# Deformable attention, an MLP and full self-attention over a feature map

A Trainium2 kernel in raw Bass, and a series of changes to it. Each change is traced through the code, then its result is given.

The kernel runs a deformable attention block, an MLP and a second, full attention over two images, with each engine's program written as its own block. Counting semaphores such as sc_ready, pr_ready and oo_saved carry the order between engines. In the last attention pe computes a unit of scores into two of PSUM banks 0 to 3, dve takes the negated maximum, act the exponential, pe transposes it through banks 4 and 5, and act and dve split it into PTH and PTL. pe then weighs V3 into banks 6 and 7, act scales the result by the reciprocal of the sum, and Pool adds its three parts into RES. The loops make 8 passes over 16 unrolled units, with two buffers for most stages and with scores running up to three units ahead.

## The inputs

The reference program's inputs, by name, type and shape:

~~~text
x: float32 [2, 256, 32, 32]
L0_conv_bn1_g: float32 [256]
L0_conv_bn1_b: float32 [256]
L0_conv_bn2_g: float32 [256]
L0_conv_bn2_b: float32 [256]
L0_conv_qw: float32 [8, 32, 32]
L0_conv_kw: float32 [8, 32, 32]
L0_conv_vw: float32 [8, 32, 32]
L0_conv_out_w: float32 [256, 256]
L0_conv_out_b: float32 [256]
L0_conv_off_dw_w: float32 [32, 1, 6, 6]
L0_conv_off_dw_b: float32 [32]
L0_conv_off_pw_w: float32 [2, 32]
L0_conv_cpb_w1: float32 [2, 64]
L0_conv_cpb_b1: float32 [64]
L0_conv_cpb_w2: float32 [64, 64]
L0_conv_cpb_b2: float32 [64]
L0_conv_cpb_w3: float32 [64, 1]
L0_conv_cpb_b3: float32 [1]
L0_conv_mlp_w1: float32 [1024, 256]
L0_conv_mlp_b1: float32 [1024]
L0_conv_mlp_w2: float32 [256, 1024]
L0_conv_mlp_b2: float32 [256]
L1_conv_W_qkv: float32 [256, 768]
L1_conv_b_qkv: float32 [768]
L1_conv_W_out: float32 [256, 256]
L1_conv_b_out: float32 [256]
~~~

## The kernel

This version passes the check below. Parts that the changes do not touch are left out, as marked.

~~~python
import concourse.bass as bass
from concourse import mybir
from contextlib import ExitStack
import numpy as np
P = 128
B, C, H, W = 2, 256, 32, 32
N = H * W
CT = C // P
T = B * CT
NH, D = 8, 32
G = B * NH
HP = P // D
KD = 8
J = KD * KD
FT = 4 * C // P
TAPS, STRIDE = 6, 4
PADW, PADR = W + 2, 36
CH = 64
HALF = N // 2
NK = N // P
BN_INV = 1.0 / float(np.sqrt(np.float32(1.0 + 1e-5)))
SCALE = D ** -0.5
CHUNKS, STEPS = 8, 64
PARTS_S = [0, 0, 1, 1, 0, 2]
PARTS_W = [0, 1, 0, 1, 2, 0]
NR = len(PARTS_S)
ROWS = 4 * NR + 3
RING = 4
AHEAD2 = 3
AHEAD1 = AHEAD2 + RING
LOG_MAX = 1.5
Q_STACK, K_STACK = [0, 0, 1, 1], [0, 1, 0, 1]
PSCALE = 2.0 ** 12
UNITS = 2 * NK
VEC = {}
# ... lines 36 to 41 left out
NVEC = _at
def build(nc, d, out):
    fp32, bf16, fp16, fp32r = mybir.dt.float32, mybir.dt.bfloat16, mybir.dt.float16, mybir.dt.float32r
    i32 = mybir.dt.int32
    ALU, ACT, AX = mybir.AluOpType, mybir.ActivationFunctionType, mybir.AxisListType
    ctx = ExitStack()
    with ctx:
        def sb(name, shape, dt=fp32):
            return ctx.enter_context(nc.sbuf_tensor(name, shape, dt))
        def sem(name):
            return ctx.enter_context(nc.semaphore(name))
        def dram(name, shape, dt):
            return nc.dram_tensor(name, shape, dt, kind="Internal").ap()
# ... lines 55 to 63 left out
        X = sb("X", [P, T, N])
        XN = sb("XN", [P, T, N])
# ... lines 66 to 95 left out
        BT = sb("BT", [P, G, HALF])
# ... lines 97 to 106 left out
        h2l = [big[:, 3, 256 * i:256 * (i + 1)].bitcast(fp16) for i in range(RING)]
        smax, ssum, srec = ([sb(f"{n}{i}", [P, NK]) for i in range(2)] for n in ("smax", "ssum", "srec"))
        pos = BT[0:2 * G, 0:4, :].rearrange("p a b -> p (a b)")
        pp = BT[0:2 * G, 4:8, :].rearrange("p a b -> p (a b)")
# ... lines 111 to 119 left out
        ps = ctx.enter_context(nc.psum_tensor("ps", [P, 8 * 512], fp32))
        def bank(i, n=1):
            return ps[:, 512 * i:512 * (i + n)]
        z1 = [bank(i) for i in (0, 1, 5, 6)]
        z2 = [bank(i) for i in (2, 3)]
        def v(name, i=0, n=1):
            a = VEC[name][0] + i
            return vec[:, a:a + n]
        ld_vec, ld_bd, ld_w1, ld_late = (sem(x) for x in ("ld_vec", "ld_bd", "ld_w1", "ld_late"))
        ld_x = [sem(f"ld_x{b}") for b in range(B)]
        cleared = sem("cleared")
        dve_chain = sem("dve_chain")
        scales_ready, xn_ready, q_ready, q_saved = (sem(x) for x in ("scales_ready", "xn_ready", "q_ready", "q_saved"))
        xT_ready, xT_saved, conv_ready, gelu_ready = (sem(x) for x in ("xT_ready", "xT_saved", "conv_ready", "gelu_ready"))
        pwl_ready, pw_ready, off_ready, gxy_ready = (sem(x) for x in ("pwl_ready", "pw_ready", "off_ready", "gxy_ready"))
        grid_out, grid_in, w1p_ready, w1_out, w1_in = (sem(x) for x in ("grid_out", "grid_in", "w1p_ready", "w1_out", "w1_in"))
        pn_ready, ln_ready, sparts_ready, s_out, s_in = (sem(x) for x in ("pn_ready", "ln_ready", "sparts_ready", "s_out", "s_in"))
        ws_ready, kv_ready, kv_saved, k_ready, v_ready, k_saved, v_saved = (
            sem(x) for x in ("ws_ready", "kv_ready", "kv_saved", "k_ready", "v_ready", "k_saved", "v_saved"))
        abs_ready, hat_ready = sem("abs_ready"), sem("hat_ready")
        q_copied, qk_ready = sem("q_copied"), sem("qk_ready")
        mv_ready, z1_ready, h1h_ready, h1l_ready, z2_ready, h2_ready, h2h_ready = (
            sem(x) for x in ("mv_ready", "z1_ready", "h1h_ready", "h1l_ready", "z2_ready", "h2_ready", "h2h_ready"))
        h2l_pool, h2l_dve, bias_ready, bias_saved = (sem(x) for x in ("h2l_pool", "h2l_dve", "bias_ready", "bias_saved"))
        bound_in, bound_ready, w2s_ready, w2sT_ready, w2_ready = (
            sem(x) for x in ("bound_in", "bound_ready", "w2s_ready", "w2sT_ready", "w2_ready"))
        shifted, exped, normed, aT_ready, aT_saved, o_ready, o_saved = (
            sem(x) for x in ("shifted", "exped", "normed", "aT_ready", "aT_saved", "o_ready", "o_saved"))
        y_ready, x1_ready, xn2_ready, hid_ready, hid_saved, m_ready, x2_ready = (
            sem(x) for x in ("y_ready", "x1_ready", "xn2_ready", "hid_ready", "hid_saved", "m_ready", "x2_ready"))
        p_ready, f_hi, f_lo = (sem(x) for x in ("p_ready", "f_hi", "f_lo"))
        parts_out = [sem("parts_out0"), sem("parts_out1")]
        rec_done, qw_scaled = sem("rec_done"), sem("qw_scaled")
        vv_ready, vv_saved = sem("vv_ready"), sem("vv_saved")
        st_in = [sem("st_in0"), sem("st_in1")]
        sc_ready, mx_ready, pr_ready, pT_ready, pTh_ready, pTl_ready, oo_ready, oo_saved = (
            sem(x) for x in ("sc_ready", "mx_ready", "pr_ready", "pT_ready", "pTh_ready", "pTl_ready", "oo_ready", "oo_saved"))
        v_split, o_sum, o_done = sem("v_split"), sem("o_sum"), sem("o_done")
        rT_ready, rT_saved, fin_ready, fin_saved, stored = (
            sem(x) for x in ("rT_ready", "rT_saved", "fin_ready", "fin_saved", "stored"))
        V = big[:, 0:4, :].rearrange("p a b -> p (a b)").rearrange("p (j n d) -> p j n d", j=NK, n=G)
        V3 = BT[:, 0:12, :].rearrange("p a b -> p (a b)").bitcast(bf16).rearrange("p (j n a d) -> p j n a d", j=NK, n=G, a=3)
        VR = big[:, 4:8, :].rearrange("p a b -> p (a b)").rearrange("p (j n d) -> p j n d", j=NK, n=G)
        RES = big[:, 4:8, :].rearrange("p a b -> p (a b)").rearrange("p (i n d) -> p i n d", i=NK, n=G)
        rT = XN
        PR = [big[:, 8, :], big[:, 9, :]]
        PTH = [big[:, 10, HALF * i:HALF * (i + 1)].bitcast(fp16) for i in range(2)]
        PTL = [big[:, 11, HALF * i:HALF * (i + 1)].bitcast(fp16) for i in range(2)]
        part = [[BT[:, 4 * i + 2 * a:4 * i + 2 * a + 2, :].rearrange("p a b -> p (a b)").bitcast(fp32r) for a in range(2)]
                for i in range(2)]
        QS = [h1h[:, 2 * i:2 * i + 2, :].rearrange("p a b -> p (a b)") for i in range(2)]
        KS = [h1l[:, 2 * i:2 * i + 2, :].rearrange("p a b -> p (a b)") for i in range(2)]
        O3 = [BT[:, 12, 96 * i:96 * (i + 1)] for i in range(2)]
        OS = [BT[:, 13, 32 * i:32 * (i + 1)] for i in range(2)]
        aneg = [sb(f"aneg{i}", [P, 1]) for i in range(2)]
        asum = [sb(f"asum{i}", [P, 1]) for i in range(4)]
        arec = [sb(f"arec{i}", [P, 1]) for i in range(2)]
        out_v = out.rearrange("b (c p) n -> p b c n", p=P)
        x_v = d["x"].rearrange("b (c p) n -> p b c n", p=P)
        block = ctx.enter_context(nc.Block())
        @block.sync
        def _(sp):
            sp.dma_start(vec[:, :], d["vecs"]).then_inc(ld_vec, 16)
            for b in range(B):
# ... lines 184 to 223 left out
            sp.dma_start(gb[:, :, :].rearrange("p a b -> p (a b)"),
                         grid_d.rearrange("a b -> (a b)").partition_broadcast(P)).then_inc(grid_in, 16)
            sp.wait_ge(ws_ready, NK)
            sp.wait_ge(q_copied, T)
            for dst, src, n in ((outw, "out_wT", CT), (m1, "m1T", CT), (m2, "m2T", FT), (wqkv, "wqkv", CT), (wout, "wout", CT)):
                sp.dma_start(dst[:, :, :], d[src].rearrange("(t p) n -> p t n", p=P)).then_inc(ld_late, 16)
            sp.dma_start(bv[:, :, :], d["bv"].partition_broadcast(P)).then_inc(ld_late, 16)
            for n in range(2 * T):
                which, t = n // T, n % T
# ... lines 233 to 236 left out
            def load_head(i, n):
                for r in range(HP):
                    sp.dma_start(QS[i][D * r:D * (r + 1), :].bitcast(fp32), q_d[Q_STACK[r], bass.ds(n * D, D), :]).then_inc(st_in[i], 16)
                    sp.dma_start(KS[i][D * r:D * (r + 1), :].bitcast(fp32), k_d[K_STACK[r], bass.ds(n * D, D), :]).then_inc(st_in[i], 16)
# ... lines 241 to 244 left out
            with sp.Fori(0, G // 2 - 1) as k:
                sp.wait_ge(sc_ready, UNITS * k + NK)
                load_head(0, 2 * k + 2)
                sp.wait_ge(sc_ready, UNITS * k + 2 * NK)
                load_head(1, 2 * k + 3)
            sp.wait_ge(sc_ready, UNITS * (G // 2 - 1) + NK)
            sp.sem_inc(st_in[0], 16 * 2 * HP)
            for n in range(T):
# ... lines 253 to 258 left out
        def _(pool):
            for m in (qw[:, :, :], kw[:, :, :], vw[:, :, :], w2T[:, :], w2bd[:, :], wl1[:, :],
                      qpad[:, :, :], pwl[:, :, :, :], sy[:, :, :, :]):
                pool.memset(m, 0.0).then_inc(cleared, 1)
            pool.wait_ge(ld_vec, 64)
            for g in range(G + 1):
                pool.tensor_copy(sx[:, g, :, :], v("one_rows").unsqueeze(2).to_broadcast((P, CHUNKS, W))).then_inc(cleared, 1)
            def spread(i, g, jj):
                shape = (P, H, W)
                pool.tensor_tensor(mv[i][:, :].rearrange("p (a b) -> p a b", a=H),
                                   sx[:, g, jj, :].unsqueeze(1).to_broadcast(shape),
                                   sy[:, g, jj, :].unsqueeze(2).to_broadcast(shape), ALU.add).then_inc(mv_ready, 1)
            pool.wait_ge(q_saved, 2 * T)
            pool.wait_ge(xT_ready, 2 * T)
            for t in range(T):
                row = PADR * t + 1
                pool.tensor_copy(XN[:, t, :].rearrange("p (a b) -> p a b", b=W), qpad[:, row:row + H, 1:1 + W]).then_inc(q_copied, 1)
            pool.wait_ge(s_in, 16 * 4 * NR)
            def low2(m):
                if m % RING != RING - 1:
                    pool.tensor_tensor(h2l[m % RING], h2[m % RING], h2h[m % RING], ALU.subtract).then_inc(h2l_pool, 1)
            spread(0, 0, 0)
            spread(1, 0, 1)
            for m in range(AHEAD2):
                pool.wait_ge(h2h_ready, m + 1)
                low2(m)
            with pool.Fori(0, G) as g:
                for m in range(AHEAD2, STEPS + AHEAD2):
                    if m % RING != RING - 1:
                        pool.wait_ge(h2h_ready, STEPS * g + m + 1)
                        low2(m)
                    if m % 8 == 5:
                        c = m // 8 + 2
                        pool.wait_ge(z1_ready, STEPS * g + 8 * (c - 1))
                        spread(c % 2, g + c // CHUNKS, c % CHUNKS)
            pool.wait_ge(ld_late, 16 * 6)
            pool.tensor_scalar(wqkv[:, :, 0:C], wqkv[:, :, 0:C], SCALE, None, ALU.mult).then_inc(qw_scaled, 1)
            pool.tensor_scalar(v("bq", 0, CT), v("bq", 0, CT), SCALE, None, ALU.mult).then_inc(qw_scaled, 1)
            pool.wait_ge(v_split, 1)
            pool.sem_inc(o_done, 2)
            with pool.Fori(0, G // 2) as k:
                for i in range(UNITS):
                    pool.wait_ge(oo_saved, UNITS * k + i + 3)
                    pool.tensor_tensor(OS[i % 2], O3[i % 2][:, 0:D], O3[i % 2][:, D:2 * D], ALU.add).then_inc(o_sum, 1)
                    pool.wait_ge(o_sum, UNITS * k + i + 1)
                    pool.tensor_tensor(RES[:, i % NK, 2 * k + i // NK, :], OS[i % 2], O3[i % 2][:, 2 * D:3 * D], ALU.add).then_inc(o_done, 1)
        @block.scalar
        def _(act):
            act.dma_start(w1s[:, :], d["cw1"]).then_inc(ld_w1, 16)
            act.wait_ge(scales_ready, 1)
            for t in range(T):
                act.wait_ge(ld_x[t // CT], 16)
                act.activation(XN[:, t, :], X[:, t, :], ACT.Identity, scale=sc[:, t % CT:t % CT + 1],
                               bias=v("bn1_b", t % CT)).then_inc(xn_ready, 1)
            for r in range(2 * T):
                act.wait_ge(xT_ready, r + 1)
                act.activation(xnT[:, r // 2, HALF * (r % 2):HALF * (r % 2 + 1)], bank(r), ACT.Identity).then_inc(xT_saved, 1)
            act.wait_ge(conv_ready, 1)
            act.activation(gel[:, :, :], conv[:, :, :], ACT.Gelu, bias=v("dw_b")).then_inc(gelu_ready, 1)
            act.wait_ge(pw_ready, 1)
            act.activation(off[:, :], ps[0:2 * G, 0:J], ACT.Tanh).then_inc(off_ready, 1)
            act.wait_ge(pn_ready, 1)
            act.activation(pp, pp, ACT.Ln, bias=1.0).then_inc(ln_ready, 1)
            act.wait_ge(pn_ready, 2)
            act.activation(pn, pn, ACT.Ln, bias=1.0).then_inc(ln_ready, 1)
            act.wait_ge(grid_in, 16)
            for i in range(NK + 1):
                dst, src, pixel = (hx[:, :], gb[:, 0, :], v("px")) if i == 0 else (wsm[:, i - 1, :], gb[:, 1, :], v("py", i - 1))
                act.activation(dst, src, ACT.Abs, scale=-1.0, bias=pixel).then_inc(abs_ready, 1)
                act.wait_ge(abs_ready, i + 1)
                act.activation(dst, dst, ACT.Relu, scale=-1.0, bias=1.0).then_inc(hat_ready, 1)
            act.wait_ge(kv_ready, 1)
            act.activation(kvs[:, :, :], bank(1)[:, 0:T * J].rearrange("p (t j) -> p t j", t=T), ACT.Identity).then_inc(kv_saved, 1)
            act.wait_ge(k_ready, 1)
            act.activation(ks[:, :, :], bank(2)[:, 0:T * J].rearrange("p (t j) -> p t j", t=T), ACT.Identity,
                           scale=SCALE).then_inc(k_saved, 1)
            act.wait_ge(v_ready, 1)
            act.activation(vs[:, :, :], bank(3).rearrange("p (t o) -> p t o", t=T), ACT.Identity).then_inc(v_saved, 1)
            def high1(m):
                act.activation(h1h[:, m % RING, :], z1[m % RING], ACT.Relu).then_inc(h1h_ready, 1)
            def relu2(m):
                act.activation(h2[m % RING], z2[m % 2], ACT.Relu, bias=cs[:, 9:10]).then_inc(h2_ready, 1)
            for m in range(RING):
                act.wait_ge(z1_ready, m + 1)
# ... lines 343 to 355 left out
            for g in range(G + 2):
                if g < G:
                    act.wait_ge(shifted, g + 1)
                    act.activation(prob[g % 4], prob[g % 4], ACT.Exp).then_inc(exped, 1)
                if g >= 2:
                    e = g - 2
# ... lines 362 to 367 left out
            for n in range(T):
                for ct in range(CT):
                    b, hf = n // 2, n % 2
                    act.wait_ge(x1_ready, CT * n + ct + 1)
                    act.activation(XN[:, CT * b + ct, HALF * hf:HALF * (hf + 1)], X[:, CT * b + ct, HALF * hf:HALF * (hf + 1)],
                                   ACT.Identity, scale=sc[:, CT + ct:CT + ct + 1], bias=v("bn2_b", ct)).then_inc(xn2_ready, 1)
            for n in range(T):
                for f in range(FT):
                    act.wait_ge(hid_ready, FT * n + f + 1)
                    act.activation(hm[:, f, :], bank(f % 4), ACT.Gelu, bias=v("mlp_b1", f)).then_inc(hid_saved, 1)
            act.wait_ge(qw_scaled, 2)
            for n in range(2 * T):
                which, t = n // T, n % T
                i = n % 2
                act.wait_ge(p_ready, n + 1)
                if n >= 2:
                    act.wait_ge(f_lo, n - 1)
                    act.wait_ge(parts_out[i], 32 * (n // 2))
                act.activation(part[i][0], bank(2 * i, 2), ACT.Identity, bias=v(("bq", "bk")[which], t % CT)).then_inc(f_hi, 1)
            def exps(u):
                act.activation(PR[u % 2], bank(2 * (u % 2), 2), ACT.Exp, bias=aneg[u % 2][:, :],
                               accum_out=asum[u % 4][:, :]).then_inc(pr_ready, 1)
            def highT(u, hf):
                act.activation(PTH[u % 2][:, HALF * hf:HALF * (hf + 1)], bank(4 + hf), ACT.Copy, scale=PSCALE).then_inc(pTh_ready, 1)
            act.wait_ge(v_split, 1)
            act.sem_inc(oo_saved, 2)
            for u in range(2):
                act.wait_ge(mx_ready, u + 1)
                exps(u)
            for hf in range(2):
                act.wait_ge(pT_ready, hf + 1)
                highT(0, hf)
            with act.Fori(0, G // 2) as k:
                for i in range(UNITS):
                    act.wait_ge(mx_ready, UNITS * k + i + 3)
                    exps(i + 2)
                    for hf in range(2):
                        act.wait_ge(pT_ready, 2 * (UNITS * k + i + 1) + hf + 1)
                        highT(i + 1, hf)
                    act.wait_ge(oo_ready, UNITS * k + i + 1)
                    act.wait_ge(rec_done, UNITS * k + i + 1)
                    act.wait_ge(o_done, UNITS * k + i + 1)
                    act.activation(O3[i % 2], bank(6 + i % 2)[:, 0:3 * D], ACT.Copy, scale=arec[i % 2][:, :]).then_inc(oo_saved, 1)
            for n in range(2 * T):
                act.wait_ge(rT_ready, n + 1)
                act.activation(rT[:, n // 2, HALF * (n % 2):HALF * (n % 2 + 1)], bank(n % 4), ACT.Identity).then_inc(rT_saved, 1)
        @block.vector
        def _(dve):
            chain = [0]
            def link(ins):
                chain[0] += 1
                ins.then_inc(dve_chain, 1)
                dve.wait_ge(dve_chain, chain[0])
            dve.wait_ge(ld_vec, 64)
            dve.tensor_scalar(sc[:, 0:CT], v("bn1_g", 0, CT), BN_INV, None, ALU.mult).then_inc(scales_ready, 1)
            dve.tensor_scalar(sc[:, CT:2 * CT], v("bn2_g", 0, CT), BN_INV, None, ALU.mult)
            dve.wait_ge(ld_w1, 16)
            link(dve.tensor_copy(w1p[:, 0, :], w1s[:, :]))
# ... lines 426 to 428 left out
            dve.wait_ge(ld_bd, 16 * (3 * HP + 4))
            link(dve.tensor_scalar(w2h[:, :], w2bd[:, :], -1.0, None, ALU.mult))
            link(dve.tensor_tensor(w2l[:, :], w2bd[:, :], w2h[:, :].bitcast(fp32), ALU.max))
            link(dve.tensor_scalar(cs[:, 0:2], v("cw1T", 0, 2), -1.0, None, ALU.mult))
            link(dve.tensor_tensor(cs[:, 0:2], cs[:, 0:2], v("cw1T", 0, 2), ALU.max))
            link(dve.tensor_tensor(cs[:, 2:3], cs[:, 0:1], cs[:, 1:2], ALU.add))
            link(dve.tensor_scalar(cs[:, 3:4], v("cb1"), -1.0, None, ALU.mult))
            link(dve.tensor_tensor(cs[:, 3:4], cs[:, 3:4], v("cb1"), ALU.max))
            link(dve.scalar_tensor_tensor(cs[:, 4:5], cs[:, 2:3], LOG_MAX, cs[:, 3:4], ALU.mult, ALU.add))
            dve.sem_inc(bound_in, 1)
            link(dve.tensor_scalar(cs[:, 5:6], v("cb2"), -1.0, None, ALU.mult))
            link(dve.tensor_tensor(cs[:, 5:6], cs[:, 5:6], v("cb2"), ALU.max))
            link(dve.tensor_scalar(cs[:, 6:7], v("cw3"), -1.0, None, ALU.mult))
            link(dve.tensor_tensor(cs[:, 6:7], cs[:, 6:7], v("cw3"), ALU.max))
            dve.wait_ge(bound_ready, 1)
            link(dve.tensor_tensor(cs[:, 7:8], bank(0)[:, 0:1], cs[:, 5:6], ALU.add))
            link(dve.tensor_tensor(cs[:, 7:8], cs[:, 7:8], cs[:, 6:7], ALU.mult))
            link(dve.tensor_scalar(cs[:, 7:8], cs[:, 7:8], 2.0 ** -40, None, ALU.max))
            link(dve.tensor_scalar(cs[:, 7:8].bitcast(i32), cs[:, 7:8].bitcast(i32), 0x7F800000, None, ALU.bitwise_and))
# ... lines 448 to 490 left out
            link(dve.tensor_tensor(pos.rearrange(r3, j=J), gridq[:, :].unsqueeze(1).to_broadcast(shape),
                                   npos[:, :].unsqueeze(2).to_broadcast(shape), ALU.subtract))
            dve.tensor_scalar(pp, pos, 0.0, None, ALU.max).then_inc(pn_ready, 1)
            dve.tensor_scalar(pn, pos, -1.0, 0.0, ALU.mult, ALU.max).then_inc(pn_ready, 1)
            dve.wait_ge(ln_ready, 2)
            link(dve.tensor_tensor(s3, pp, pn, ALU.subtract))
# ... lines 497 to 501 left out
            for k in range(NK):
                dve.wait_ge(hat_ready, k + 2)
                dve.tensor_tensor(wsm[:, k, :], wsm[:, k, :], hx[:, :], ALU.mult).then_inc(ws_ready, 1)
            def low1(m):
                dve.scalar_tensor_tensor(h1l[:, m % RING, :], z1[m % RING], 0.0, h1h[:, m % RING, :].bitcast(fp32),
                                         ALU.max, ALU.subtract).then_inc(h1l_ready, 1)
            def high2(m):
                dve.tensor_copy(h2h[m % RING], h2[m % RING]).then_inc(h2h_ready, 1)
# ... lines 510 to 532 left out
            def normalise(e):
                pr = prob[e % 4].rearrange("p (i j) -> p i j", j=J)
                dve.wait_ge(exped, e + 1)
                link(dve.tensor_reduce(ssum[e % 2][:, :], pr, AX.X, ALU.add))
                link(dve.reciprocal(srec[e % 2][:, :], ssum[e % 2][:, :]))
                dve.tensor_tensor(pr, pr, srec[e % 2][:, :].unsqueeze(2).to_broadcast(shape), ALU.mult).then_inc(normed, 1)
            for g in range(G):
                sim = bank(g % 2).rearrange("p (i j) -> p i j", j=J)
                dve.wait_ge(qk_ready, g + 1)
                link(dve.tensor_reduce(smax[g % 2][:, :], sim, AX.X, ALU.max))
                link(dve.tensor_scalar(smax[g % 2][:, :], smax[g % 2][:, :], v("cb3"), None, ALU.add))
                if g >= 4:
                    dve.wait_ge(aT_ready, g - 3)
# ... lines 546 to 557 left out
            for n in range(T):
                b, hf = n // 2, n % 2
                for ct in range(CT):
                    r = CT * n + ct
                    xs = X[:, CT * b + ct, HALF * hf:HALF * (hf + 1)]
                    dve.wait_ge(m_ready, r + 1)
                    dve.wait_ge(xn2_ready, r + 1)
                    dve.scalar_tensor_tensor(xs, bank(4 + r % 4), v("mlp_b2", ct), xs, ALU.add, ALU.add).then_inc(x2_ready, 1)
            for n in range(2 * NK):
                b, jt = n // NK, n % NK
                dve.wait_ge(vv_ready, n + 1)
                dve.tensor_tensor(V[:, jt, NH * b:NH * (b + 1), :], bank(4 + n % 4)[:, 0:C].rearrange("p (n d) -> p n d", d=D),
                                  bv[:, :, :], ALU.add).then_inc(vv_saved, 1)
            dve.wait_ge(qw_scaled, 2)
            for n in range(2 * T):
                which, t = n // T, n % T
                i = n % 2
                dve.wait_ge(f_hi, n + 1)
                dve.scalar_tensor_tensor(part[i][1], bank(2 * i, 2), v(("bq", "bk")[which], t % CT), part[i][0].bitcast(fp32),
                                         ALU.add, ALU.subtract).then_inc(f_lo, 1)
            for i in range(2):
                dve.wait_ge(parts_out[i], 32 * T)
            dve.wait_ge(vv_saved, 2 * NK)
            link(dve.tensor_scalar(VR, V, 1.0 / PSCALE, None, ALU.mult))
            link(dve.tensor_copy(V3[:, :, :, 0, :], VR))
            link(dve.tensor_tensor(VR, VR, V3[:, :, :, 0, :], ALU.subtract))
            link(dve.tensor_copy(V3[:, :, :, 1, :], VR))
            link(dve.tensor_tensor(V3[:, :, :, 2, :], VR, V3[:, :, :, 1, :], ALU.subtract))
            dve.sem_inc(v_split, 1)
            def maxes(u):
                dve.tensor_reduce(aneg[u % 2][:, :], bank(2 * (u % 2), 2), AX.X, ALU.max, negate=True).then_inc(mx_ready, 1)
            def lowT(u, hf):
                half = slice(HALF * hf, HALF * (hf + 1))
                dve.scalar_tensor_tensor(PTL[u % 2][:, half], bank(4 + hf), PSCALE, PTH[u % 2][:, half],
                                         ALU.mult, ALU.subtract).then_inc(pTl_ready, 1)
            for u in range(3):
                dve.wait_ge(sc_ready, u + 1)
                if u == 2:
                    dve.wait_ge(pr_ready, 1)
                maxes(u)
            for hf in range(2):
                dve.wait_ge(pTh_ready, hf + 1)
                lowT(0, hf)
            with dve.Fori(0, G // 2) as k:
                for i in range(UNITS):
                    dve.wait_ge(sc_ready, UNITS * k + i + 4)
                    dve.wait_ge(pr_ready, UNITS * k + i + 2)
                    maxes(i + 3)
                    dve.wait_ge(oo_saved, UNITS * k + i + 1)
                    dve.reciprocal(arec[i % 2][:, :], asum[i % 4][:, :]).then_inc(rec_done, 1)
                    for hf in range(2):
                        dve.wait_ge(pTh_ready, 2 * (UNITS * k + i + 1) + hf + 1)
                        lowT(i + 1, hf)
            for n in range(2 * T):
                b, ct, hf = n // 4, n // 2 % 2, n % 2
                xs = X[:, CT * b + ct, HALF * hf:HALF * (hf + 1)]
                dve.wait_ge(fin_ready, n + 1)
                dve.scalar_tensor_tensor(xs, bank(4 + n % 4), v("b_out", ct), xs, ALU.add, ALU.add).then_inc(fin_saved, 1)
        @block.tensor
        def _(pe):
            pe.wait_ge(bound_in, 1)
            pe.matmul(bank(0)[:, 0:1], w2l[:, :].bitcast(fp32), cs[:, 4:5], start=True, stop=True).then_inc(bound_ready, 1)
            pe.wait_ge(w2s_ready, 1)
            pe.wait_ge(ld_vec, 64)
            pe.transpose(bank(0)[:, 0:P], w2T[:, :], ident[:, :]).then_inc(w2sT_ready, 1)
            pe.wait_ge(w2_ready, 1)
            for t in range(T):
                pe.wait_ge(xn_ready, t + 1)
                for hf in range(2):
                    pe.matmul(bank(2 * t + hf), qw[:, t % CT, :], XN[:, t, HALF * hf:HALF * (hf + 1)],
                              start=True, stop=True).then_inc(q_ready, 1)
            pe.wait_ge(ld_vec, 64)
            for r in range(2 * T):
# ... lines 631 to 660 left out
            def layer1(m, g):
                c, q, hf = m // 8, m % 8 // 2, m % 2
                if m % 8 == 0:
                    pe.wait_ge(mv_ready, CHUNKS * g + c + 1)
                pe.matmul(z1[m % RING], wl1[32 * q:32 * q + ROWS, :], mv[c % 2][32 * q:32 * q + ROWS, HALF * hf:HALF * (hf + 1)],
                          start=True, stop=True).then_inc(z1_ready, 1)
            def layer2(m, g):
                pe.wait_ge(h1l_ready, STEPS * g + m + 1)
                pe.matmul(z2[m % 2], w2h[:, :], h1h[:, m % RING, :], start=True, stop=False)
                pe.matmul(z2[m % 2], w2h[:, :], h1l[:, m % RING, :], start=False, stop=False)
                pe.matmul(z2[m % 2], w2l[:, :], h1h[:, m % RING, :], start=False, stop=True).then_inc(z2_ready, 1)
            def layer3(m, g):
                c, q, hf = m // 8, m % 8 // 2, m % 2
                if m % RING == RING - 1:
                    pe.wait_ge(h2l_dve, STEPS // RING * g + (m + 1) // RING)
                else:
                    pe.wait_ge(h2l_pool, (STEPS - STEPS // RING) * g + m + 1 - (m + 1) // RING)
                a = P - 1 - (J * hf + 8 * q + c)
                pe.matmul(bank(4), w3s[:, a:a + P], h2h[m % RING], start=(m == 0), stop=False)
                return pe.matmul(bank(4), w3s[:, a:a + P], h2l[m % RING], start=False, stop=(m == STEPS - 1))
# ... lines 681 to 698 left out
            def sims(g):
                t, h = g // HP, g % HP
                if g >= 2:
                    pe.wait_ge(shifted, g - 1)
                for i in range(4):
                    pe.matmul(bank(g % 2)[:, P * i:P * (i + 1)], BT[:, g, P * i:P * (i + 1)], ident[:, :],
                              start=(i == 0), stop=False, skip_group_check=True)
                for i in range(NK):
                    c = P * (i % 4) + J * (i // 4)
                    last = pe.matmul(bank(g % 2)[:, c:c + J], XN[D * h:D * (h + 1), t, P * i:P * (i + 1)],
                                     ks[D * h:D * (h + 1), t, :], start=False, stop=True, skip_group_check=True)
                last.then_inc(qk_ready, 1)
# ... lines 711 to 717 left out
            for g in range(G):
# ... lines 719 to 732 left out
                if h == HP - 1:
                    last.then_inc(o_ready, 1)
            pe.wait_ge(ld_late, 16 * 6)
            pe.wait_ge(o_saved, T)
            for n in range(T):
# ... lines 738 to 767 left out
            pe.wait_ge(x2_ready, 2 * T)
            wv = wqkv[:, :, :].rearrange("p t (k n) -> p t k n", k=3)
            for n in range(2 * NK):
                b, jt = n // NK, n % NK
                if n >= 4:
                    pe.wait_ge(vv_saved, n - 3)
                for kt in range(CT):
                    last = pe.matmul(bank(4 + n % 4)[:, 0:C], X[:, CT * b + kt, P * jt:P * (jt + 1)], wv[:, kt, 2, :],
                                     start=(kt == 0), stop=(kt == CT - 1))
                last.then_inc(vv_ready, 1)
            pe.wait_ge(qw_scaled, 2)
            for n in range(2 * T):
                which, t = n // T, n % T
                b, mt = t // CT, t % CT
                if n >= 2:
                    pe.wait_ge(f_lo, n - 1)
                for hf in range(2):
                    for kt in range(CT):
                        last = pe.matmul(bank(2 * (n % 2) + hf), wv[:, kt, which, P * mt:P * (mt + 1)],
                                         X[:, CT * b + kt, HALF * hf:HALF * (hf + 1)], start=(kt == 0), stop=(kt == CT - 1))
                last.then_inc(p_ready, 1)
            def scores(u):
                i, it = u // NK % 2, u % NK
                for jh in range(2):
                    last = pe.matmul(bank(2 * (u % 2) + jh), QS[i][:, P * it:P * (it + 1)], KS[i][:, HALF * jh:HALF * (jh + 1)],
                                     start=True, stop=True)
                last.then_inc(sc_ready, 1)
            def turn(u, hf):
                for i in range(4):
                    jt = 4 * hf + i
                    last = pe.transpose(bank(4 + hf)[:, P * i:P * (i + 1)], PR[u % 2][:, P * jt:P * (jt + 1)], ident[:, :])
                last.then_inc(pT_ready, 1)
            def weigh(u, k):
                for jt in range(NK):
                    for pT in (PTH, PTL):
                        last = pe.matmul(bank(6 + u % 2)[:, 0:3 * D], pT[u % 2][:, P * jt:P * (jt + 1)],
                                         V3[:, jt, 2 * k + u // NK, :, :].rearrange("p a d -> p (a d)"),
                                         start=(jt == 0 and pT is PTH), stop=(jt == NK - 1 and pT is PTL))
                last.then_inc(oo_ready, 1)
            pe.wait_ge(v_split, 1)
            pe.wait_ge(f_lo, 2 * T)
            pe.wait_ge(st_in[0], 16 * 2 * HP)
            scores(0)
            scores(1)
            pe.wait_ge(pr_ready, 1)
            scores(2)
            turn(0, 0)
            turn(0, 1)
            with pe.Fori(0, G // 2) as k:
                for i in range(UNITS):
                    if i + 3 == NK:
                        pe.wait_ge(st_in[1], 16 * 2 * HP * (k + 1))
                    if i + 3 == UNITS:
                        pe.wait_ge(st_in[0], 16 * 2 * HP * (k + 2))
                    pe.wait_ge(pr_ready, UNITS * k + i + 2)
                    scores(i + 3)
                    for hf in range(2):
                        pe.wait_ge(pTh_ready, 2 * (UNITS * k + i) + hf + 1)
                        pe.wait_ge(pTl_ready, 2 * (UNITS * k + i) + hf + 1)
                        turn(i + 1, hf)
                    pe.wait_ge(oo_saved, UNITS * k + i + 1)
                    weigh(i, k)
            pe.wait_ge(o_done, UNITS * (G // 2) + 2)
            pe.wait_ge(pTl_ready, 2 * (UNITS * (G // 2) + 1))
            for n in range(2 * T):
                t, hf = n // 2, n % 2
# ... lines 834 to 850 left out
def kernel(**inputs):
# ... lines 852 to 857 left out
    def col(x):
        return x.reshape(-1, P).T
    def rep(x, n):
        return _np.tile(x, (n, 1))
# ... lines 862 to 875 left out
    arrays = {
        "x": a["x"].reshape(B, C, N), "vecs": vecs, "ident": _np.eye(P, dtype=_np.float32),
        "gridj": _np.concatenate([_np.tile(j % KD, (G, 1)), _np.tile(j // KD, (G, 1))]).astype(_np.float32),
        "gridq": _np.tile(gq, (2 * G, 1)),
# ... lines 880 to 886 left out
    d = {k: nc.dram_tensor("in_" + k, v.shape, _mybir.dt.from_np(v.dtype), kind="ExternalInput").ap() for k, v in arrays.items()}
    out = nc.dram_tensor("out", (B, C, N), _mybir.dt.float32, kind="ExternalOutput").ap()
# ... lines 889 to 892 left out
~~~

## The check

Each version is built for the chip and then run in the instruction-level simulator with its race detector on. The run must end, and the outputs must be finite and agree with the reference within bounds. A version can fail by a data race (a PSUM bank conflict among them), a semaphore race, a deadlock, NaN or inf, wrong values, a read of memory that it has not written, or a refusal by the build. The simulator fills memory that was never written with NaN and refuses most reads of bytes that still belong to an earlier tile.

## Change 1, to the kernel above

~~~diff
--- before.py
+++ after.py
@@ -810,17 +810,17 @@
             scores(0)
             scores(1)
             pe.wait_ge(pr_ready, 1)
-            scores(2)
             turn(0, 0)
             turn(0, 1)
             with pe.Fori(0, G // 2) as k:
                 for i in range(UNITS):
-                    if i + 3 == NK:
+                    if i + 2 == NK:
                         pe.wait_ge(st_in[1], 16 * 2 * HP * (k + 1))
-                    if i + 3 == UNITS:
+                    if i + 2 == UNITS:
                         pe.wait_ge(st_in[0], 16 * 2 * HP * (k + 2))
+                    pe.wait_ge(pr_ready, UNITS * k + i + 1)
+                    scores(i + 2)
                     pe.wait_ge(pr_ready, UNITS * k + i + 2)
-                    scores(i + 3)
                     for hf in range(2):
                         pe.wait_ge(pTh_ready, 2 * (UNITS * k + i) + hf + 1)
                         pe.wait_ge(pTl_ready, 2 * (UNITS * k + i) + hf + 1)
~~~

The change drops scores(2) from the tensor engine's prologue and makes its loop issue scores(i + 2) in place of scores(i + 3), with the waits on st_in and pr_ready shifted to suit. Two things are to be checked: whether sc_ready reaches every count that dve awaits, up to the last pass of its loop, and whether each st_in wait precedes the first scores call that reads the reloaded QS and KS.

The prologue of pe issues scores(0) and scores(1), and its loop makes 8 × 16 = 128 calls of scores(i + 2). Each call increments sc_ready once, so the loop ends with 130. dve still runs three units ahead: `dve.wait_ge(sc_ready, UNITS * k + i + 4)` asks for 112 + 15 + 4 = 131 at k = 7, i = 15.

scores(8) is the first call on QS[1] and KS[1], scores(16) the first on the reloaded QS[0] and KS[0]. The tests `i + 2 == NK` and `i + 2 == UNITS` hold at i = 6 and i = 14, directly before those calls, so the st_in waits stand where they should.

The stop at 131 spreads to the other engines. dve halts before its 128th reciprocal, so rec_done stays at 127. act awaits 128, so oo_saved stays at 2 + 127 = 129. Pool awaits oo_saved 130, so o_done stays at 129. pe has left its loop and awaits o_done 130, so it can raise nothing further, and dve never sees 131.

Verdict: it deadlocks.

Result: the version deadlocked.

~~~text
DeadlockException: Deadlock detected!
simulate(): machine quiescent with 6 timeline(s) still parked — deadlock:
  The program has branches, so an instruction said to be still to come may never run.
  Core 0: DVE is stuck at I-3116 (EventSemaphore, just before kernel.py:588): sc_ready (Sem182) is 130 and must be >= 131. Everything found on this core that adds to it has run; PE I-5634 (Matmult, kernel.py:792) is the last in program order.
  Core 0: PL is stuck at I-828 (TensorTensor, kernel.py:302): oo_saved (Sem189) is 129 and must be >= 130. ACT I-1548 (Activation, kernel.py:410) adds 1 on each pass of its loop, and ACT is stuck in that loop at I-1819; 15 more instructions would add to it.
[cut]
~~~

## Change 2, to the kernel above

~~~diff
--- before.py
+++ after.py
@@ -149,7 +149,7 @@
             sem(x) for x in ("y_ready", "x1_ready", "xn2_ready", "hid_ready", "hid_saved", "m_ready", "x2_ready"))
         p_ready, f_hi, f_lo = (sem(x) for x in ("p_ready", "f_hi", "f_lo"))
         parts_out = [sem("parts_out0"), sem("parts_out1")]
-        rec_done, qw_scaled = sem("rec_done"), sem("qw_scaled")
+        max_done, rec_done = sem("max_done"), sem("rec_done")
         vv_ready, vv_saved = sem("vv_ready"), sem("vv_saved")
         st_in = [sem("st_in0"), sem("st_in1")]
         sc_ready, mx_ready, pr_ready, pT_ready, pTh_ready, pTl_ready, oo_ready, oo_saved = (
@@ -171,6 +171,7 @@
         KS = [h1l[:, 2 * i:2 * i + 2, :].rearrange("p a b -> p (a b)") for i in range(2)]
         O3 = [BT[:, 12, 96 * i:96 * (i + 1)] for i in range(2)]
         OS = [BT[:, 13, 32 * i:32 * (i + 1)] for i in range(2)]
+        amax = [sb(f"amax{i}", [P, 1]) for i in range(2)]
         aneg = [sb(f"aneg{i}", [P, 1]) for i in range(2)]
         asum = [sb(f"asum{i}", [P, 1]) for i in range(4)]
         arec = [sb(f"arec{i}", [P, 1]) for i in range(2)]
@@ -291,9 +292,6 @@
                         c = m // 8 + 2
                         pool.wait_ge(z1_ready, STEPS * g + 8 * (c - 1))
                         spread(c % 2, g + c // CHUNKS, c % CHUNKS)
-            pool.wait_ge(ld_late, 16 * 6)
-            pool.tensor_scalar(wqkv[:, :, 0:C], wqkv[:, :, 0:C], SCALE, None, ALU.mult).then_inc(qw_scaled, 1)
-            pool.tensor_scalar(v("bq", 0, CT), v("bq", 0, CT), SCALE, None, ALU.mult).then_inc(qw_scaled, 1)
             pool.wait_ge(v_split, 1)
             pool.sem_inc(o_done, 2)
             with pool.Fori(0, G // 2) as k:
@@ -375,7 +373,6 @@
                 for f in range(FT):
                     act.wait_ge(hid_ready, FT * n + f + 1)
                     act.activation(hm[:, f, :], bank(f % 4), ACT.Gelu, bias=v("mlp_b1", f)).then_inc(hid_saved, 1)
-            act.wait_ge(qw_scaled, 2)
             for n in range(2 * T):
                 which, t = n // T, n % T
                 i = n % 2
@@ -385,7 +382,7 @@
                     act.wait_ge(parts_out[i], 32 * (n // 2))
                 act.activation(part[i][0], bank(2 * i, 2), ACT.Identity, bias=v(("bq", "bk")[which], t % CT)).then_inc(f_hi, 1)
             def exps(u):
-                act.activation(PR[u % 2], bank(2 * (u % 2), 2), ACT.Exp, bias=aneg[u % 2][:, :],
+                act.activation(PR[u % 2], bank(2 * (u % 2), 2), ACT.Exp, scale=SCALE, bias=aneg[u % 2][:, :],
                                accum_out=asum[u % 4][:, :]).then_inc(pr_ready, 1)
             def highT(u, hf):
                 act.activation(PTH[u % 2][:, HALF * hf:HALF * (hf + 1)], bank(4 + hf), ACT.Copy, scale=PSCALE).then_inc(pTh_ready, 1)
@@ -399,11 +396,11 @@
                 highT(0, hf)
             with act.Fori(0, G // 2) as k:
                 for i in range(UNITS):
-                    act.wait_ge(mx_ready, UNITS * k + i + 3)
-                    exps(i + 2)
                     for hf in range(2):
                         act.wait_ge(pT_ready, 2 * (UNITS * k + i + 1) + hf + 1)
                         highT(i + 1, hf)
+                    act.wait_ge(mx_ready, UNITS * k + i + 3)
+                    exps(i + 2)
                     act.wait_ge(oo_ready, UNITS * k + i + 1)
                     act.wait_ge(rec_done, UNITS * k + i + 1)
                     act.wait_ge(o_done, UNITS * k + i + 1)
@@ -568,7 +565,6 @@
                 dve.wait_ge(vv_ready, n + 1)
                 dve.tensor_tensor(V[:, jt, NH * b:NH * (b + 1), :], bank(4 + n % 4)[:, 0:C].rearrange("p (n d) -> p n d", d=D),
                                   bv[:, :, :], ALU.add).then_inc(vv_saved, 1)
-            dve.wait_ge(qw_scaled, 2)
             for n in range(2 * T):
                 which, t = n // T, n % T
                 i = n % 2
@@ -584,25 +580,25 @@
             link(dve.tensor_copy(V3[:, :, :, 1, :], VR))
             link(dve.tensor_tensor(V3[:, :, :, 2, :], VR, V3[:, :, :, 1, :], ALU.subtract))
             dve.sem_inc(v_split, 1)
-            def maxes(u):
-                dve.tensor_reduce(aneg[u % 2][:, :], bank(2 * (u % 2), 2), AX.X, ALU.max, negate=True).then_inc(mx_ready, 1)
+            def maxes(u, done):
+                dve.tensor_reduce(amax[u % 2][:, :], bank(2 * (u % 2), 2), AX.X, ALU.max).then_inc(max_done, 1)
+                dve.wait_ge(max_done, done)
+                dve.tensor_scalar(aneg[u % 2][:, :], amax[u % 2][:, :], -SCALE, None, ALU.mult).then_inc(mx_ready, 1)
             def lowT(u, hf):
                 half = slice(HALF * hf, HALF * (hf + 1))
                 dve.scalar_tensor_tensor(PTL[u % 2][:, half], bank(4 + hf), PSCALE, PTH[u % 2][:, half],
                                          ALU.mult, ALU.subtract).then_inc(pTl_ready, 1)
-            for u in range(3):
+            for u in range(2):
                 dve.wait_ge(sc_ready, u + 1)
-                if u == 2:
-                    dve.wait_ge(pr_ready, 1)
-                maxes(u)
+                maxes(u, u + 1)
             for hf in range(2):
                 dve.wait_ge(pTh_ready, hf + 1)
                 lowT(0, hf)
             with dve.Fori(0, G // 2) as k:
                 for i in range(UNITS):
-                    dve.wait_ge(sc_ready, UNITS * k + i + 4)
-                    dve.wait_ge(pr_ready, UNITS * k + i + 2)
-                    maxes(i + 3)
+                    dve.wait_ge(sc_ready, UNITS * k + i + 3)
+                    dve.wait_ge(pr_ready, UNITS * k + i + 1)
+                    maxes(i + 2, UNITS * k + i + 3)
                     dve.wait_ge(oo_saved, UNITS * k + i + 1)
                     dve.reciprocal(arec[i % 2][:, :], asum[i % 4][:, :]).then_inc(rec_done, 1)
                     for hf in range(2):
@@ -775,7 +771,6 @@
                     last = pe.matmul(bank(4 + n % 4)[:, 0:C], X[:, CT * b + kt, P * jt:P * (jt + 1)], wv[:, kt, 2, :],
                                      start=(kt == 0), stop=(kt == CT - 1))
                 last.then_inc(vv_ready, 1)
-            pe.wait_ge(qw_scaled, 2)
             for n in range(2 * T):
                 which, t = n // T, n % T
                 b, mt = t // CT, t % CT
~~~

The change moves SCALE from wqkv and bq into exps and aneg, removes qw_scaled, splits maxes in two through amax and max_done, runs it one unit later, and puts exps after highT. Two things are to be checked: whether the waits among scores(i + 3), maxes(i + 2), highT(i + 1) and exps(i + 2) can always be met, and whether SCALE enters the exponent exactly once, in score and maximum alike.

Let p be UNITS * k + i. pe's pass p awaits pr_ready p + 2, from act's pass p - 1 or prologue, and pTh_ready and pTl_ready counts of unit p, from the passes before. maxes(p + 2) awaits sc_ready p + 3, from pe's pass p - 1 or prologue, and pr_ready p + 1, from act's pass p - 2 or prologue. highT(p + 1) needs turn(p + 1, hf) of pe's pass p; exps(p + 2) needs maxes(p + 2), which heads dve's pass p. oo_saved and o_done start at 2, so pe and dve await oo_saved, and act awaits o_done, from two passes back; Pool awaits oo_saved from act's pass p. pr_ready p + 2 shows that exps(p + 1), and maxes(p + 1) before it, are done with the banks of scores(p + 3), and pr_ready p + 1 that exps(p) is done with the aneg that maxes(p + 2) rewrites. No wait looks forward, and dve's last sc_ready count is 130 of 131.

Pool's multiplications of wqkv and bq are gone with every qw_scaled wait; pe keeps its wait on ld_late. The Trainium skill's page "ScalarE: Activation LUTs" gives func(scale * in + bias), so the exponent is SCALE * s - SCALE * amax, each term scaled once. Unit u awaits max_done u + 1 (1, 2, then p + 3), so aneg is formed from a finished amax.

Verdict: it passes the check.

Result: the version passed the check.

## Change 3, to the kernel above

~~~diff
--- before.py
+++ after.py
@@ -375,7 +375,6 @@
                 for f in range(FT):
                     act.wait_ge(hid_ready, FT * n + f + 1)
                     act.activation(hm[:, f, :], bank(f % 4), ACT.Gelu, bias=v("mlp_b1", f)).then_inc(hid_saved, 1)
-            act.wait_ge(qw_scaled, 2)
             for n in range(2 * T):
                 which, t = n // T, n % T
                 i = n % 2
~~~

The change removes the scalar engine's own wait on qw_scaled ahead of the loop that writes part[i][0]. Two things are to be checked: whether the wait on p_ready already places the activation's read of v("bq") after Pool's scaling of it, and whether the first writes of part[i][0] into BT stay ordered after every earlier access to those bytes.

Pool scales wqkv and v("bq", 0, CT) and increments qw_scaled after each, so count 2 means that both are done. pe keeps `pe.wait_ge(qw_scaled, 2)` ahead of its projection loop, and p_ready is incremented by the last matmul of each turn of that loop. act's first step after the removed line is `act.wait_ge(p_ready, n + 1)` with n = 0. p_ready 1 therefore contains qw_scaled 2, and the activation reads the scaled bias.

part[0][0] covers BT slots 0 and 1, part[1][0] slots 4 and 5. sims(g) reads those slots as matmul operands, and these matmuls stand before the projection loop in pe's program. The Trainium skill's page "TensorE: Matmul & The Clock Gate" states that matmuls complete in program order, so p_ready lies behind them. Any other order that the removed wait carried came from Pool through qw_scaled, and reaches act through pe's wait and p_ready all the same. Between the removed line and the first write of BT stands no other act instruction that could start sooner.

Verdict: it passes the check.

Result: the version passed the check.
